# A change to a kernel

A Trainium2 kernel in raw Bass. Each change is traced through the code before it is run; then its result is given, and at the end why.

## The inputs

From the reference program:

~~~python
kernel_name = 'mk_gps_d4_gnn_r32_4ba3d9'
~~~

The reference program's inputs, by name, type and shape:

~~~text
x: float32 [3125, 256]
src: int32 [50000]
dst: int32 [50000]
edge_attr_128: float32 [50000, 128]
edge_type_2: int32 [50000]
L0_gnn_W1: float32 [256, 256]
L0_gnn_att_src1: float32 [4, 64]
L0_gnn_att_dst1: float32 [4, 64]
L0_gnn_b1: float32 [256]
L0_gnn_W2: float32 [256, 256]
L0_gnn_att_src2: float32 [4, 64]
L0_gnn_att_dst2: float32 [4, 64]
L0_gnn_b2: float32 [256]
L0_mix_Wq: float32 [256, 256]
L0_mix_bq: float32 [256]
L0_mix_Wk: float32 [256, 256]
L0_mix_bk: float32 [256]
L0_mix_Wv: float32 [256, 256]
L0_mix_bv: float32 [256]
L0_mix_Wfc: float32 [256, 256]
L0_mix_bfc: float32 [256]
L0_ffn_gate_w: float32 [256, 8]
L0_ffn_gate_b: float32 [8]
L0_ffn_W1: float32 [8, 256, 512]
L0_ffn_b1: float32 [8, 512]
L0_ffn_W2: float32 [8, 512, 256]
L0_ffn_b2: float32 [8, 256]
L1_gnn_W1: float32 [256, 256]
L1_gnn_W2: float32 [256, 256]
L1_mix_w_qkv: float32 [256, 768]
L1_mix_b_qkv: float32 [768]
L1_mix_kln_g: float32 [32]
L1_mix_kln_b: float32 [32]
L1_mix_vln_g: float32 [32]
L1_mix_vln_b: float32 [32]
L1_mix_w1: float32 [256, 256]
L1_mix_b1: float32 [256]
L1_mix_w2: float32 [256, 256]
L1_mix_b2: float32 [256]
L1_ffn_gate_w: float32 [256, 8]
L1_ffn_gate_b: float32 [8]
L1_ffn_w1: float32 [8, 256, 1024]
L1_ffn_b1: float32 [8, 1024]
L1_ffn_w2: float32 [8, 1024, 256]
L1_ffn_b2: float32 [8, 256]
L2_gnn_Wn: float32 [256, 256]
L2_gnn_bn: float32 [256]
L2_gnn_We: float32 [256, 128]
L2_gnn_be: float32 [256]
L2_gnn_attn: float32 [1, 1, 256]
L2_mix_W_qkv: float32 [256, 384]
L2_mix_W_out: float32 [128, 256]
L2_mix_b_out: float32 [256]
L2_ffn_gate_w: float32 [256, 16]
L2_ffn_gate_b: float32 [16]
L2_ffn_w1: float32 [16, 256, 512]
L2_ffn_b1: float32 [16, 512]
L2_ffn_w2: float32 [16, 512, 256]
L2_ffn_b2: float32 [16, 256]
L2_ffn_gamma: float32 [256]
L2_ffn_beta: float32 [256]
L3_gnn_Wk: float32 [2, 256, 256]
L3_gnn_Wq: float32 [2, 256, 256]
L3_gnn_Wv: float32 [2, 256, 256]
L3_gnn_Wa: float32 [2, 256, 256]
L3_gnn_Watt: float32 [2, 32, 2, 8, 8]
L3_gnn_Wmsg: float32 [2, 32, 2, 8, 8]
L3_gnn_pri: float32 [2, 32, 2]
L3_gnn_skip: float32 [2]
L3_mix_w_qkv: float32 [1536, 256]
L3_mix_w_out: float32 [256, 512]
L3_mix_b_out: float32 [256]
L3_ffn_router_w: float32 [8, 256]
L3_ffn_w1: float32 [8, 256, 256]
L3_ffn_b1: float32 [8, 256]
L3_ffn_w2: float32 [8, 256, 256]
L3_ffn_b2: float32 [8, 256]
~~~

## The kernel

This version passes the check below. Parts that the changes do not touch are left out, as marked.

~~~python
from contextlib import ExitStack
import concourse.bass as bass
from concourse import mybir
F32 = mybir.dt.float32
BF16 = mybir.dt.bfloat16
I32 = mybir.dt.int32
U32 = mybir.dt.uint32
ALU = mybir.AluOpType
ACT = mybir.ActivationFunctionType
AX = mybir.AxisListType
N, D, E = 3125, 256, 50000
P = 125
# ... lines 13 to 15 left out
TE = 416
# ... lines 17 to 29 left out
def later(i, n=2):
    return not isinstance(i, int) or i >= n
def piped(eng, count, stages, unroll=4):
    first = -(-(max(lag for lag, _ in stages) + unroll) // unroll) * unroll
    def step(i, u):
        for lag, body in stages:
            if not isinstance(i, int) or 0 <= i - lag < count:
# ... lines 37 to 45 left out
class Core:
# ... lines 47 to 49 left out
    def dram(self, name, shape, dt=F32):
        return self.nc.dram_tensor(name, shape, dt, kind="Internal").ap()
class Phase:
    def __init__(self, core, name):
        self.core, self.nc, self.name = core, core.nc, name
# ... lines 55 to 76 left out
    core.ident = keep.sb("ident", [128, 128])
    core.ones = keep.sb("ones", [128, 128])
    core.tri = keep.sb("tri", [128, 128])
    core.low = keep.sb("low", [128, 128])
    core.iota = keep.sb("iota", [128, 128])
    core.iotap = keep.sb("iotap", [128, 1])
    core.minusp = keep.sb("minusp", [128, 1])
# ... lines 84 to 99 left out
def sort_edges(core, keep):
    ins = core.ins
    core.e_src = keep.sb("e_src", [128, TE], I32)
    core.e_srct = keep.sb("e_srct", [128, TE], I32)
    core.e_row = keep.sb("e_row", [128, TE])
    core.e_loc = keep.sb("e_loc", [128, TE])
    core.e_first = keep.sb("e_first", [128, TE])
    core.t_dst = keep.sb("t_dst", [104, 4])
    core.t_open = keep.sb("t_open", [104, 4])
    core.e_ee = keep.sb("e_ee", [128, TE])
    core.e_blk = keep.sb("e_blk", [1, TE], I32)
    core.locrow = core.dram("locrow", (TE * 128,))
    core.locrow16 = core.dram("locrow16", (TE * 128,), BF16)
    core.resets = core.dram("resets", (2, TE, 128))
    core.chain = core.dram("chain", (3, 2 * TE))
# ... lines 115 to 121 left out
    with Phase(core, "prep") as keep2:
# ... lines 123 to 128 left out
        with Phase(core, "digits") as ph:
# ... lines 130 to 180 left out
            def _(act):
                for i in range(2):
                    act.wait_ge(turned, i + 1)
                    act.copy(rowsb[:, i, :, :], pt[:, :, :]).then_inc(rows_out, 1)
# ... lines 185 to 273 left out
        with Phase(core, "place") as ph:
# ... lines 275 to 283 left out
            stage = ph.sb("stage", [P, 4, G, 4], I32)
# ... lines 285 to 323 left out
            def _(v):
# ... lines 325 to 328 left out
                def hots(g, b):
                    v.wait_ge(rows_in[b % 2], 32 * (g // 2 + 1) if isinstance(g, int) else 16 * (g - b % 2 + 2))
                    if later(g, 4):
# ... lines 332 to 346 left out
                def run_on(j):
                    def body(g, b):
# ... lines 349 to 352 left out
                        if j or later(g, 1):
# ... lines 354 to 358 left out
                def score(g, b):
                    v.wait_ge(attr_in[b % 2], 16 * (g // 2 + 1) if isinstance(g, int) else 8 * (g - b % 2 + 2))
# ... lines 361 to 367 left out
                def place(g, b):
# ... lines 369 to 375 left out
                    if later(g, 4):
                        v.wait_ge(scat[b], G * 16 * (g // 4) if isinstance(g, int) else G * 4 * (g - b))
                    v.tensor_copy(pos[:, b, :], posf2[:, :])
                    v.tensor_copy(stage[:, b, :, 0:3], rec[:, bass.ds(g * G, G), 0:3])
                    v.tensor_scalar(stage[:, b, :, 3].bitcast(F32), ee[:, b, :], wea[:, 128:129], None, ALU.add)
# ... lines 381 to 384 left out
            def _(gp):
                def scatter(g, b):
                    gp.wait_ge(placed, g + 1)
                    gp.nop(nofuse=True)
                    for j in range(G):
                        gp.indirect_dma_start(recs, bass.IndirectOffsetOnAxis(ap=pos[:, b, j:j + 1].bitcast(U32), axis=0),
                                              stage[:, b, j, :], None).then_inc(scat[b], 16)
# ... lines 392 to 394 left out
    with Phase(core, "cols") as ph:
        R, J = 104, 4
# ... lines 397 to 524 left out
def edge_pass(core, name, kind, H, CT, acc, refs, crow, table, idx, look=None):
    nc = core.nc
    NCH, R, HT = TE // CT, CT * H, CT // 2
    W = table.shape[1]
    F = D if kind == "hgt" else 0
    X = F + D
    WO = D + H + (H if kind == "gat" else 0)
    QT = 1 if kind == "ee" else CT // 4
    LT = BF16 if kind == "gat" else F32
    with Phase(core, name) as ph:
        ix = ph.sb("ix", [128, 8, CT], I32)
        g = ph.sb("g", [128, 4, CT, max(F + WO, W)])
        here = ph.sb("here", [128, 2, CT, P + 1])
        stage = ph.sb("stage", [P + 1, 2, CT, WO])
# ... lines 539 to 547 left out
        if kind != "ee":
            hot = ph.sb("hot", [128, 2, CT * 128], LT)
            found = ph.psum("found", [128, 2, 512])
        if kind == "gat":
# ... lines 552 to 554 left out
        if kind == "ee":
# ... lines 556 to 560 left out
        s_kept = [ph.sem(f"kept{b}") for b in range(4)]
        s_hot, s_found, s_prod, s_raw, s_rows, s_top, s_back, s_x, s_ex, s_msg, s_here, s_out, s_staged, s_added = (
            ph.sem(n) for n in ("hot", "found", "prod", "raw", "rows", "top", "back", "x", "ex", "msg", "here", "out", "staged", "added"))
        block = ph.block()
        def every(k, b, n, per):
            return per * (k // n + 1) if isinstance(k, int) else per // n * (k - b % n + n)
        @block.gpsimd
        def _(gp):
            def indices(k, b):
                gp.tensor_copy(ix[:, b, :], idx[:, bass.ds(k * CT, CT)]).then_inc(s_ix, 1)
            def gather(k, b):
                if later(k, 4):
                    gp.wait_ge(s_out, CT * (k - 3))
                gp.wait_ge(s_ix, k + 1)
                gp.nop(nofuse=True)
                for j in range(CT):
                    gp.indirect_dma_start(g[:, b % 4, j, 0:W], None, table,
                                          bass.IndirectOffsetOnAxis(ap=ix[:, b, j:j + 1].bitcast(U32), axis=0)).then_inc(s_g[b % 4], 16)
            piped(gp, NCH, [(0, indices), (1, gather)], 8)
        @block.sync
        def _(sp):
            def load_masks(k, b):
                if later(k):
                    sp.wait_ge(s_top, k - 1)
                    sp.nop(nofuse=True)
                for i in range(2):
                    sp.dma_start(masks[:, b % 2, i, :], core.resets[i, bass.ds(k * CT, CT), :].unsqueeze(1).to_broadcast([CT, H, 128])
                                 ).then_inc(s_mask[b % 2], 16)
            def load_locs(k, b):
                if later(k):
                    sp.wait_ge(s_found, k - 1)
                sp.dma_start(hot[:, b % 2, :], (core.locrow16 if kind == "gat" else core.locrow)[bass.ds(k * CT * 128, CT * 128)].partition_broadcast(128)).then_inc(s_loc[b % 2], 16)
            def keep(h):
                def body(k, b):
                    sp.wait_ge(s_staged, CT * k + HT * (h + 1))
                    sp.dma_start(crow[bass.ds(k * CT + h * HT, HT), :].unsqueeze(0), stage[P:P + 1, b % 2, h * HT:h * HT + HT, 0:D + H]).then_inc(s_kept[h + 2 * (b % 2)], 16)
                return body
            piped(sp, NCH, ([(0, load_locs)] if kind != "ee" else []) + [(0, load_masks), (3, keep(0)), (3, keep(1))])
            for q in range(4):
                sp.wait_ge(s_kept[q], 8 * NCH)
        @block.tensor
        def _(pe):
            def find(k, b):
                pe.wait_ge(s_hot, k + 1)
                if isinstance(k, int) and k == 0:
                    pe.wait_ge(s_parts, 1)
                if later(k):
                    pe.wait_ge(s_raw, k - 1)
                for j in range(CT):
                    if j % 4 == 0:
                        blks = blocks_of(core, mybir.EngineType.PE, k * CT + j, 4)
                    mm = pe.matmul(found[:, b % 2, j * 3 * H:(j + 1) * 3 * H], hot[0:P, b % 2, 128 * j:128 * j + 128],
                                   parts[:, bass.ds(blks[j % 4], 1), :, :].rearrange("p o h s -> p (o h s)"), start=True, stop=True)
                mm.then_inc(s_found, 1)
            def queries(k, b):
                pe.wait_ge(s_hot, k + 1)
                blks = blocks_of(core, mybir.EngineType.PE, k * CT, CT)
                if later(k, 1):
                    pe.wait_ge(s_prod, k)
                for h in range(2):
                    for j in range(HT):
                        mm = pe.matmul(found[:, h, j * D:j * D + D], hot[0:P, b % 2, 128 * (h * HT + j):128 * (h * HT + j) + 128],
                                       look[:, bass.ds(blks[h * HT + j], 1), :].rearrange("p o c -> p (o c)"), start=True, stop=True)
                mm.then_inc(s_found, 1)
            def turn(k, b):
                pe.wait_ge(s_raw, k + 1)
                if later(k, 1):
                    pe.wait_ge(s_top, k)
                pe.transpose(rows[:, 0:128], raw[:, b % 2, :, :].rearrange("p t h -> p (t h)"), core.ident[:, :]).then_inc(s_rows, 1)
            def turn_back(k, b):
                pe.wait_ge(s_top, k + 1)
                if later(k, 1):
                    pe.wait_ge(s_x, k)
                pe.nop(nofuse=True)
                pe.transpose(back[:, 0:R], top[:, b % 2, :], core.ident[0:R, 0:R]).then_inc(s_back, 1)
            def total(h):
                def body(k, b):
                    if h == 0:
                        pe.wait_ge(s_here, QT * (k + 1))
                        if kind != "ee":
# ... lines 641 to 647 stand in the diff
                piped(pe, NCH, [(0, turn), (1, total(0)), (0, turn_back), (1, total(1))])
            elif kind == "gat":
                piped(pe, NCH, [(1, turn), (2, total(0)), (1, turn_back), (2, total(1)), (0, find)])
            else:
                piped(pe, NCH, [(2, total(0)), (2, total(1)), (1, turn), (0, queries), (1, turn_back)])
        @block.scalar
        def _(act):
            def one_hot(k, b):
                act.wait_ge(s_loc[b % 2], every(k, b, 2, 16))
                act.activation(hot[:, b % 2, :], hot[:, b % 2, :], ACT.Abs, bias=core.minusp[:, 0:1])
                act.drain()
                act.activation(hot[:, b % 2, :], hot[:, b % 2, :], ACT.Relu, bias=core.ones[:, 0:1], scale=-1.0).then_inc(s_hot, 1)
            def exponent(k, b):
                act.wait_ge(s_x, k + 1)
                to = ex[:, b % 2, :].unsqueeze(2) if kind == "ee" else g[:, b, :, X:X + H]
# ... lines 663 to 668 stand in the diff
                    for t in range(h * HT, h * HT + HT):
                        act.wait_ge(s_out, CT * k + t + 1)
                        act.copy(stage[:, b % 2, t, :], out[:, t % 4, 0:WO]).then_inc(s_staged, 1)
                return body
            if kind == "gat":
                piped(act, NCH, [(3, take(0)), (2, exponent), (3, take(1)), (0, one_hot)])
            elif kind == "hgt":
                piped(act, NCH, [(3, take(0)), (3, take(1)), (2, exponent), (0, one_hot)])
            else:
                piped(act, NCH, [(1, take(0)), (0, exponent), (1, take(1))])
        @block.vector
        def _(v):
            if kind == "gat":
                v.tensor_copy(parts[:, :, :, 0], look)
                v.drain()
                v.tensor_tensor(left[:, 0, :, :], look, parts[:, :, :, 0], ALU.subtract)
                v.drain()
                v.tensor_copy(parts[:, :, :, 1], left[:, 0, :, :])
                v.drain()
                v.tensor_tensor(left[:, 1, :, :], left[:, 0, :, :], parts[:, :, :, 1], ALU.subtract)
                v.drain()
                v.tensor_copy(parts[:, :, :, 2], left[:, 1, :, :]).then_inc(s_parts, 1)
            v.memset(acc[:, :, 0:WO], 0.0)
            v.drain()
            def score(k, b):
                v.wait_ge(s_g[b], every(k, b, 4, 16 * CT))
                if later(k):
                    v.wait_ge(s_back, k - 1)
                    v.wait_ge(s_x, k - 1)
                r = raw[:, b % 2, :, :]
                if kind == "gat":
                    v.wait_ge(s_found, k + 1)
                    v.tensor_reduce(sums[:, :, :], found[:, b % 2, 0:3 * R].rearrange("p (t h s) -> p t h s", h=H, s=3), AX.X, ALU.add)
                    v.drain()
                    v.tensor_tensor(sums[:, :, :], sums[:, :, :], g[:, b, :, D:D + H], ALU.add)
                    v.drain()
                    v.scalar_tensor_tensor(out=r, in0=sums[:, :, :], scalar=0.2, in1=sums[:, :, :], op0=ALU.mult, op1=ALU.max).then_inc(s_raw, 1)
                elif kind == "ee":
                    e = g[:, b, :, D + 1:D + 2]
                    v.tensor_tensor(e, e, core.e_ee[:, bass.ds(k * CT, CT)].unsqueeze(2), ALU.add)
                    v.drain()
                    v.scalar_tensor_tensor(out=r, in0=e, scalar=0.01, in1=e, op0=ALU.mult, op1=ALU.max).then_inc(s_raw, 1)
                else:
                    v.wait_ge(s_found, k + 1)
                    kw = g[:, b, :, 0:D]
                    v.tensor_tensor(kw, kw, found[:, :, :].rearrange("p h (t c) -> p (h t) c", c=D), ALU.mult).then_inc(s_prod, 1)
                    v.drain()
                    v.tensor_reduce(r, g[:, b, :, 0:D].rearrange("p t (h d) -> p t h d", h=H), AX.X, ALU.add).then_inc(s_raw, 1)
            def scan(k, b):
                v.wait_ge(s_rows, k + 1)
                v.wait_ge(s_mask[b % 2], every(k, b, 2, 32))
                if later(k):
                    v.wait_ge(s_back, k - 1)
                v.tensor_tensor_scan(fwd[:, :], masks[:, b % 2, 0, :], rows[:, 0:128], -BIG, ALU.add, ALU.max)
            def scan_back(k, b):
                v.drain()
                v.tensor_tensor_scan(top[:, b % 2, ::-1], masks[:, b % 2, 1, ::-1], fwd[:, ::-1], -BIG, ALU.add, ALU.max).then_inc(s_top, 1)
            def edges_here(q):
                def body(k, b):
                    if q == 0 and later(k):
                        v.wait_ge(s_out, CT * (k - 1))
                    v.tensor_tensor(here[:, b % 2, 4 * q:4 * q + 4, :], core.iota[:, 0:P + 1].unsqueeze(1).to_broadcast([128, 4, P + 1]),
                                    core.e_row[:, bass.ds(k * CT + 4 * q, 4)].unsqueeze(2).to_broadcast([128, 4, P + 1]), ALU.is_equal
                                    ).then_inc(s_here, 1)
                return body
            def half_here(q):
                def body(k, b):
                    if q == 0 and later(k):
                        v.wait_ge(s_out, CT * (k - 1))
                    ins = v.tensor_tensor(here[:, b % 2, HT * q:HT * q + HT, :], core.iota[:, 0:P + 1].unsqueeze(1).to_broadcast([128, HT, P + 1]),
                                          core.e_row[:, bass.ds(k * CT + HT * q, HT)].unsqueeze(2).to_broadcast([128, HT, P + 1]), ALU.is_equal)
                    if q == 1:
                        ins.then_inc(s_here, 1)
                return body
            def weighed_here(q):
                def body(k, b):
                    if q == 0:
                        v.wait_ge(s_ex, k + 1)
                        if later(k):
                            v.wait_ge(s_out, CT * (k - 1))
                    for t in (2 * q, 2 * q + 1):
                        ins = v.tensor_scalar(here[:, b % 2, t, :], core.iota[:, 0:P + 1], core.e_row[:, bass.ds(k * CT + t, 1)], ex[:, b % 2, t:t + 1],
                                              ALU.is_equal, ALU.mult)
                    if q == 3:
                        ins.then_inc(s_here, 1)
                return body
            def less(k, b):
                v.wait_ge(s_back, k + 1)
                if later(k):
                    v.wait_ge(s_ex, k - 1)
                if kind == "gat":
                    v.tensor_tensor(g[:, b, :, D + H:WO], backv, core.e_first[:, bass.ds(k * CT, CT)].unsqueeze(2).to_broadcast([128, CT, H]), ALU.mult)
                v.tensor_tensor(x[:, b % 2, :, :], raw[:, b % 2, :, :], backv, ALU.subtract).then_inc(s_x, 1)
                v.tensor_copy(refs[:, :, bass.ds(k, 1)].rearrange("r s o -> r (s o)"), top[:, b % 2, 0:128:127])
            def weigh(q):
                def body(k, b):
                    if q == 0:
                        v.wait_ge(s_ex, k + 1)
                    m = g[:, b, 4 * q:4 * q + 4, F:X].rearrange("p g (h d) -> p g h d", h=H)
                    v.tensor_tensor(m, m, g[:, b, 4 * q:4 * q + 4, X:X + H].unsqueeze(3).to_broadcast([128, 4, H, D // H]), ALU.mult).then_inc(s_msg, 1)
                return body
            blks = [None] * CT
            def add(t):
# ... lines 772 to 782 stand in the diff
                piped(v, NCH, [now(score), add(4), now(scan), add(5), now(scan_back), add(6), now(edges_here(0)), add(7), now(edges_here(1)),
                               add(0), now(less), add(1), now(weigh(0)), add(2), now(weigh(1)), add(3)])
            elif kind == "ee":
                piped(v, NCH, [now(score), add(4), now(scan), add(5), now(scan_back), add(6), now(less), add(7), now(weighed_here(0)), add(0),
                               now(weighed_here(1)), add(1), now(weighed_here(2)), add(2), now(weighed_here(3)), add(3)])
            else:
                piped(v, NCH, [now(score), add(0), now(half_here(0)), now(scan), add(1), now(scan_back), add(2), now(half_here(1)), now(less), add(3), now(weigh(0))])
def edge_join(core, name, H, CT, acc, refs, crow, tops):
    NCH, R, J = TE // CT, CT * H, 4
    WA = D + 2 * H
    WC = WA + (H + 1 if tops else 0)
    with Phase(core, name) as ph:
        rule = ph.sb("rule", [H, 3, 2 * TE])
        vals = ph.sb("vals", [H, 2 * TE])
        fwd = ph.sb("fwd", [H, 2 * TE])
        ref = ph.sb("ref", [H, 2 * TE + 1])
        fac = ph.sb("fac", [H, 2 * TE + 1])
        part = ph.sb("part", [104, J, WC])
        at = ph.sb("at", [104, NT, J])
        hot = ph.sb("hot", [104, 2, J, P])
        off = ph.sb("off", [104, NT])
        keep = ph.sb("keep", [P, 2])
        p_sel = ph.psum("p_sel", [H, 2, 512])
        p_fac = ph.psum("p_fac", [104, 3, J, H])
        p_out = ph.psum("p_out", [P, 2, 512])
        loaded, parts_in, sel, scaled, fac_ready, turned, hot_s, out_s, joined = (
            ph.sem(n) for n in ("loaded", "parts_in", "sel", "scaled", "fac_ready", "turned", "hot", "outs", "joined"))
        block = ph.block()
        @block.sync
        def _(sp):
            for i in range(3):
                sp.dma_start(rule[:, i, :], core.chain[i, :].partition_broadcast(H)).then_inc(loaded, 16)
            for j in range(J):
                sp.dma_start(part[:, j, 0:D + H], crow[104 * j:104 * j + 104, :]).then_inc(parts_in, 16)
        @block.tensor
        def _(pe):
            for s in range(2):
                for j in range(CT):
                    mm = pe.matmul(p_sel[:, s, j * NCH:j * NCH + NCH], core.ident[0:R, j * H:j * H + H], refs[:, s, :], start=True, stop=True)
            mm.then_inc(sel, 1)
            pe.wait_ge(fac_ready, 1)
            for i, (m, o) in enumerate(((fac, 1), (fac, 0)) + (((ref, 0),) if tops else ())):
                for j in range(J):
                    mm = pe.matmul(p_fac[:, i, j, :], m[:, 208 * j + o:208 * j + o + 207:2], core.ident[0:H, 0:H], start=True, stop=True)
            mm.then_inc(turned, 1)
            for t in range(NT):
                pe.wait_ge(hot_s, t + 1)
                if t >= 2:
                    pe.wait_ge(joined, t - 1)
                for j in range(J):
                    mm = pe.matmul(p_out[:, t % 2, 0:WC], hot[:, t % 2, j, :], part[:, j, :], start=(j == 0), stop=(j == J - 1))
                mm.then_inc(out_s, 1)
        @block.scalar
        def _(act):
            act.wait_ge(scaled, 1)
            act.activation(fac[:, 1:], fwd[:, :], ACT.Exp).then_inc(fac_ready, 1)
        @block.vector
        def _(v):
            v.memset(fac[:, 0:1], 0.0)
            v.memset(ref[:, 0:1], 0.0)
            v.tensor_scalar(off[:, :], core.iota[0:104, 0:NT], -float(P), None, ALU.mult)
            v.drain()
            v.tensor_tensor(at[:, :, :], core.t_dst[:, :].unsqueeze(1).to_broadcast([104, NT, J]), off[:, :].unsqueeze(2).to_broadcast([104, NT, J]), ALU.add)
            v.wait_ge(loaded, 48)
            v.wait_ge(sel, 1)
            for s in range(2):
                def woven(a):
                    return a.rearrange("h (k j s) -> h s j k", j=CT, s=2)[:, s, :, :]
                v.tensor_tensor(woven(vals[:, :]), p_sel[:, s, 0:TE].rearrange("h (j k) -> h j k", j=CT), woven(rule[:, 2, :]), ALU.add)
            v.drain()
            v.tensor_tensor_scan(fwd[:, :], rule[:, 0, :], vals[:, :], -BIG, ALU.add, ALU.max)
            v.drain()
            v.tensor_tensor_scan(ref[:, 2 * TE:0:-1], rule[:, 1, ::-1], fwd[:, ::-1], -BIG, ALU.add, ALU.max)
            v.drain()
            v.tensor_tensor(fwd[:, :], vals[:, :], ref[:, 1:], ALU.subtract)
            v.drain()
            v.sem_inc(scaled, 1)
            v.wait_ge(turned, 1)
            v.wait_ge(parts_in, 64)
            for j in range(J):
# ... lines 863 to 896 left out
def edge_sums(core, name, acc, table, idx):
    nc = core.nc
    with Phase(core, name) as ph:
# ... lines 900 to 905 left out
        s_here, s_out, s_added = ph.sem("here"), ph.sem("out"), ph.sem("added")
        block = ph.block()
        @block.gpsimd
        def _(gp):
            def indices(i, b):
                gp.tensor_copy(ix[:, b, :], idx[:, bass.ds(i * EG, EG)]).then_inc(s_ix, 1)
            def gather(i, b):
                if later(i, 4):
                    gp.wait_ge(s_out, EG * (i - 3))
# ... lines 915 to 921 left out
        def _(pe):
            def total(i, b):
                pe.wait_ge(s_here, i + 1)
                pe.wait_ge(s_g[b], 16 * EG * (i // 4 + 1) if isinstance(i, int) else 4 * EG * (i - b + 4))
                for j in range(EG):
                    if later(i, 1):
                        pe.wait_ge(s_added, EG * (i - 1) + j + 1)
                    pe.matmul(out[:, j, 0:D], here[:, b, j, :], g[:, b, j, :], start=True, stop=True).then_inc(s_out, 1)
            piped(pe, NG, [(1, total)])
        @block.vector
        def _(v):
            v.memset(acc[:, :, :], 0.0)
            v.drain()
            def edges_here(i, b):
                if later(i, 4):
                    v.wait_ge(s_out, EG * (i - 3))
# ... lines 938 to 941 left out
            def add_tile(j):
                def add(i, b):
                    if j == 0:
                        blks[:] = blocks_of(core, mybir.EngineType.DVE, i * EG, EG)
                    slot = acc[:, bass.ds(blks[j], 1), :].rearrange("p o c -> p (o c)")
                    v.wait_ge(s_out, EG * i + j + 1)
                    if j or later(i, 1):
                        v.wait_ge(s_added, EG * i + j)
                    v.tensor_tensor(slot, slot, out[:, j, 0:D], ALU.add).then_inc(s_added, 1)
# ... lines 951 to 980 left out
def normalize(core, name, src, dst, G=1, gain=None):
# ... lines 982 to 1043 left out
def project(core, name, src, w, M, use, bias=None, table=None):
    mode, dst = use
    cuts = [(c, min(c + 512, M)) for c in range(0, M, 512)]
    with Phase(core, name) as ph:
# ... lines 1048 to 1058 left out
        def _(pe):
            def turn(t, b):
                pe.wait_ge(s_rows, t + 1)
                if later(t):
# ... lines 1063 to 1066 left out
            def multiply(t, b):
                pe.wait_ge(s_xt, t + 1)
                if later(t):
# ... lines 1070 to 1076 left out
        def _(act):
            def lay(t, b):
                act.wait_ge(s_turn, t + 1)
                if later(t, 4):
                    act.wait_ge(s_mm, t - 3)
                act.copy(xt[:, b, :, :], ptv[:, b % 2, :, :]).then_inc(s_xt, 1)
            each(act, NT, lay, 4, peel=True)
        @block.vector
        def _(v):
            def stage(t, b):
                if later(t, 4):
# ... lines 1088 to 1092 left out
            def take(t, b):
                v.wait_ge(s_mm, t + 1)
                if mode == "pass" and later(t, 4):
                    v.wait_ge(s_stored[b], 4 * (t - b) if not isinstance(t, int) else 16 * (t // 4))
                if mode == "copy" and bias is None:
# ... lines 1098 to 1112 left out
            piped(v, NT, [(0, stage), (3, take)])
# ... lines 1114 to 1172 left out
def gat(core, name, src, g, W, att_src, att_dst, b):
    H, CT = 4, 8
    ins = core.ins
    th, crow = core.dram(f"{name}_th", (N, D + H)), core.dram(f"{name}_crow", (TE, D + H))
    with Phase(core, name) as ph:
# ... lines 1178 to 1181 left out
        with Phase(core, f"{name}_w") as pw:
# ... lines 1183 to 1185 left out
            project(core, f"{name}_h", src, w, D + 2 * H, ("copy", g), table=th)
# ... lines 1187 to 1229 left out
def gram(core, name, kv, K, left, right, out, sums=None):
    C = K // 128
    W = kv.shape[2]
    with Phase(core, name) as ph:
# ... lines 1234 to 1239 left out
        def _(pe):
            def product(t, b):
                pe.wait_ge(s_st, t + 1)
                first, end = isinstance(t, int) and t == 0, isinstance(t, int) and t == NT - 1
# ... lines 1244 to 1252 left out
        def _(v):
            def take(t, b):
                if later(t, 4):
# ... lines 1256 to 1335 left out
def linear_mix(core, name, src, dst, mode, K, W, scale, kv_w, q_t, out_w, kv_b=None, q_b=None, out_b=None, prepare=None, sums=False):
    C = K // 128
    with Phase(core, name) as ph:
        a = ph.sb("a", [128, 2, D])
        cvec = ph.sb("cvec", [P, D])
        with Phase(core, f"{name}_kvs") as pk:
# ... lines 1342 to 1360 left out
            with Phase(core, f"{name}_kv") as pv:
                kv = pv.sb("kv", [P, NT, 2 * K])
                with Phase(core, f"{name}_w") as pw:
                    w = weights(core, pw, "w", 2 * K, kv_w)
                    b = rowvec(core, pw, "b", 2 * K, *kv_b, parts=P) if kv_b is not None else None
                    project(core, f"{name}_project", src, w, 2 * K, ("copy", kv), bias=b)
# ... lines 1367 to 1392 left out
def moe(core, name, x, out, TOP, NE, F, gate_w, gate_b, w1, b1, w2, b2, func, weigh, capacity=None):
# ... lines 1394 to 1398 left out
    with Phase(core, name) as ph:
# ... lines 1400 to 1409 left out
        with Phase(core, f"{name}_route") as pr:
# ... lines 1411 to 1416 left out
            before = pr.sb("before", [P, NT + 1, NE])
# ... lines 1418 to 1429 left out
            with Phase(core, f"{name}_gate") as pg:
                gw = weights(core, pg, "gw", NE, gate_w)
                gb = rowvec(core, pg, "gb", NE, gate_b, parts=P) if gate_b is not None else None
                project(core, f"{name}_logits", x, gw, NE, ("copy", lg), bias=gb)
# ... lines 1434 to 1590 left out
        with Phase(core, f"{name}_experts") as pe_:
# ... lines 1592 to 1610 left out
            def _(sp):
                def load(t, b):
                    if later(t, 4):
# ... lines 1614 to 1619 left out
            def w_in(eng, t, b):
                eng.wait_ge(s_w[b], 48 * (t // 4 + 1) if isinstance(t, int) else 12 * (t - b + 4))
            @block.gpsimd
            def _(gp):
                def gather(t, b):
                    if later(t, 4):
# ... lines 1626 to 1632 left out
            def _(pe):
                def turn(t, b):
                    pe.wait_ge(s_x[b], 16 * (t // 4 + 1) if isinstance(t, int) else 4 * (t - b + 4))
                    if later(t):
# ... lines 1637 to 1640 left out
                def up(t, b):
                    w_in(pe, t, b)
                    pe.wait_ge(s_xt, t + 1)
                    if later(t):
# ... lines 1645 to 1650 left out
                def down(t, b):
                    pe.wait_ge(s_ht, t + 1)
                    if later(t):
# ... lines 1654 to 1659 left out
            def _(v):
                def lay(t, b):
                    v.wait_ge(s_turn, t + 1)
                    if later(t):
                        v.wait_ge(s_up, t - 1)
                    v.tensor_copy(xt[:, b % 2, :, :].rearrange("p k c -> p (k c)"), px[:, b % 2, 0:256]).then_inc(s_xt, 1)
                def result(t, b):
                    v.wait_ge(s_down, t + 1)
                    if later(t, 4):
                        v.wait_ge(s_o[b], 4 * (t - b) if not isinstance(t, int) else 16 * (t // 4))
# ... lines 1670 to 1675 left out
            def _(act):
                act.dma_start(b2s[:, :, :].rearrange("p e c -> p (e c)"), b2.rearrange("e c -> (e c)").partition_broadcast(128)).then_inc(s_b2, 16)
                def middle(t, b):
                    act.wait_ge(s_up, t + 1)
                    w_in(act, t, b)
                    if later(t):
# ... lines 1682 to 1692 left out
        with Phase(core, f"{name}_combine") as pc:
# ... lines 1694 to 1699 left out
            def _(gp):
                def gather(t, b):
                    if later(t, 4):
# ... lines 1703 to 1709 left out
            def _(v):
                def add(t, b):
                    v.wait_ge(s_in[b], 16 * TOP * (t // 4 + 1) if isinstance(t, int) else 4 * TOP * (t - b + 4))
# ... lines 1713 to 1746 left out
def layer1(core, x, xn):
# ... lines 1748 to 1750 left out
    with Phase(core, "l1") as ph:
        g = ph.sb("g", [P, NT, D])
        with Phase(core, "l1_w") as pw:
            w = weights(core, pw, "w", D, ins["L1_gnn_W2T"])
            project(core, "l1_rows", xn, w, D, ("copy", g), table=table)
# ... lines 1756 to 1762 left out
        with Phase(core, "l1_gain") as pg:
# ... lines 1764 to 1772 left out
            linear_mix(core, "l1_mix", xn, g, "copy", D, 32, 1.0 / N, ins["L1_mix_kv"], ins["L1_mix_WqT"], None,
# ... lines 1774 to 1776 left out
        with Phase(core, "l1_h") as ph2:
# ... lines 1778 to 1782 left out
            project(core, "l1_up", g, w, D, ("copy", h), bias=b1)
# ... lines 1784 to 1809 left out
def layer2(core, x, xn):
    ins = core.ins
    normalize(core, "l2_norm", x, xn)
    CT = 8
    table, crow = core.dram("l2_table", (N, D + 2)), core.dram("l2_crow", (TE, D + 1))
    with Phase(core, "l2") as ph:
# ... lines 1816 to 1818 left out
        with Phase(core, "l2_w") as pw:
# ... lines 1820 to 1828 left out
            project(core, "l2_rows", xn, w, D + 2, ("copy", acc), bias=b, table=table)
# ... lines 1830 to 1854 left out
def hgt(core, name, l, src, dst):
    ins = core.ins
    H, CT = 32, 4
    table, crow = core.dram(f"{name}_tkm", (N, 2, 2 * D)), core.dram(f"{name}_crow", (TE, D + H))
    with Phase(core, name) as ph:
# ... lines 1860 to 1902 left out
        with Phase(core, f"{name}_edges") as pe:
# ... lines 1904 to 1906 left out
            with Phase(core, f"{name}_q") as pq:
                q = pq.sb("q", [P, NT, D])
                with Phase(core, f"{name}_qw") as pw:
                    w = weights(core, pw, "w", D, ins["L3_gnn_Wq"][l])
                    project(core, f"{name}_qp", src, w, D, ("copy", q))
                edge_pass(core, f"{name}_ep", "hgt", H, CT, acc, refs, crow, table.rearrange("n t c -> (n t) c"), core.e_srct, look=q)
# ... lines 1913 to 1929 left out
def layer3(core, x, xn):
    ins = core.ins
    normalize(core, "l3_norm", x, xn)
    with Phase(core, "l3") as ph:
# ... lines 1934 to 1936 left out
        for l in range(2):
            hgt(core, f"l3_hgt{l}", l, x, x)
# ... lines 1939 to 1953 left out
    core = Core(nc, ins, out)
# ... lines 1955 to 1963 left out
def lay_out(i):
# ... lines 1965 to 1980 left out
    put["L1_mix_kv_b"], put["L1_mix_q_b"] = b[256:].copy(), b[:256].copy()
# ... lines 1982 to 1999 left out
def kernel(**inputs):
# ... lines 2001 to 2004 left out
    for name, a in lay_out(inputs).items():
        arrays[f"in_{name}"] = a
        ins[name] = nc.dram_tensor(f"in_{name}", a.shape, mybir.dt.from_np(a.dtype), kind="ExternalInput").ap()
    out = nc.dram_tensor("out", (N, D), F32, kind="ExternalOutput").ap()
    build(nc, ins, out)
    return _run(nc, [arrays], core_ids=[0]).results[0]["out"]
~~~

## The check

Each version is built for the chip and then run in the instruction-level simulator with its race detector on. The run must end, and the outputs must be finite and agree with the reference within bounds. A version can fail by a data race, a semaphore race, a deadlock, NaN or inf, wrong values, a read of memory that it has not written, or a refusal by the build. The simulator fills memory that was never written with NaN and refuses most reads of bytes that still belong to an earlier tile. The race detector takes semaphore waits and drains, with what follows from them, as order. Queue order serves between TensorE's matmuls and transposes, except in the row-tile case below; on another engine it does not order a compute instruction's write after an earlier compute instruction's read, whatever the distance. It also counts as data races, when nothing orders them, two engines on one PSUM bank and 32-partition quadrant, reads included; two matmuls from different row tiles of one tiling mode into one bank and quadrant; and two Pool instructions in which different Q7 cores both read or both write the same 16 partitions, the cores being counted from each operand's start partition. A wait on an engine's compute instruction covers its earlier compute instructions. Most reads of SBUF or PSUM bytes last written under another tensor's name are refused, padding included.

## Change 1, to the kernel above

~~~diff
--- before.py
+++ after.py
@@ -641,7 +641,7 @@
                             pe.wait_ge(s_msg, QT * (k + 1))
                     for t in range(h * HT, h * HT + HT):
                         if later(k, 1) or t >= 4:
-                            pe.wait_ge(s_staged, CT * k + t - 3)
+                            pe.wait_ge(s_added if kind == "hgt" else s_staged, CT * k + t - 3)
                         pe.matmul(out[:, t % 4, 0:WO], here[:, b % 2, t, :], g[:, b, t, F:F + WO], start=True, stop=True).then_inc(s_out, 1)
                 return body
             if kind == "ee":
@@ -663,6 +663,12 @@
                 act.activation(to, x[:, b % 2, :, :], ACT.Exp).then_inc(s_ex, 1)
             def take(h):
                 def body(k, b):
+                    if kind == "hgt":
+                        if later(k):
+                            act.wait_ge(s_kept[h + 2 * (b % 2)], every(k, b, 2, 16) - 16 if isinstance(k, int) else 8 * (k - b % 2))
+                        act.wait_ge(s_out, CT * k + HT * (h + 1))
+                        act.copy(stage[96:P + 1, b % 2, h * HT:h * HT + HT, :], out[96:P + 1, h * HT:h * HT + HT, 0:WO]).then_inc(s_staged, HT)
+                        return
                     if later(k):
                         act.wait_ge(s_kept[h + 2 * (b % 2)], every(k, b, 2, 16) - 16 if isinstance(k, int) else 8 * (k - b % 2))
                         act.wait_ge(s_added, CT * (k - 2) + HT * (h + 1))
@@ -772,11 +778,11 @@
                 def body(k, b):
                     if t % HT == 0:
                         blks[t:t + HT] = blocks_of(core, mybir.EngineType.DVE, k * CT + t, HT)
-                    v.wait_ge(s_staged, CT * k + t + 1)
+                    v.wait_ge(s_staged, CT * k + (HT * (t // HT + 1) if kind == "hgt" else t + 1))
                     if t or later(k, 1):
                         v.wait_ge(s_added, CT * k + t)
                     slot = acc[:, bass.ds(blks[t], 1), 0:WO].rearrange("p o c -> p (o c)")
-                    v.tensor_tensor(slot, slot, stage[0:P, b % 2, t, :], ALU.add).then_inc(s_added, 1)
+                    v.tensor_tensor(slot, slot, out[0:P, t, 0:WO] if kind == "hgt" else stage[0:P, b % 2, t, :], ALU.add).then_inc(s_added, 1)
                 return (2 if t >= HT and kind != "hgt" else 1), body
             now = lambda body: (0, body)
             if kind == "gat":
~~~

### Trace

1. The hunks in order.
 - PE `total`: for hgt the wait before reusing bank `out[:, t % 4]` moves from `s_staged` to `s_added`, same count.
 - ACT `take`: hgt gets its own body, with one copy per half of partitions 96 to 125 from `out` to `stage`, increment `HT`, and no `s_added` wait.
 - DVE `add`: hgt waits for the whole half in `s_staged` and reads `out[0:P, t, 0:WO]` from PSUM.
 - gat and ee keep their old text on every path.

2. hgt passes H=32, CT=4, so HT=2, QT=1, WO=288, F=256, NCH=104. `t` runs 0 to 3, so `t % 4 == t` and the new `out[.., h*HT:h*HT+HT, 0:WO]` names entries 0,1 or 2,3. The declaration of `out` is left out; 288 fp32 are 1152 bytes, within a 2 KiB bank. The old code already sliced `0:WO` and all P+1 rows of it.

3. Are the operands legal? The ACT copy starts at partition 96 on both sides with 30 rows, inside one quadrant. It reads fp32 from PSUM and writes SBUF. If the entries lie in separate banks it spans two; the Trainium skill's advanced details page says one instruction may read several PSUM banks. The DVE add has one PSUM input, `out`; `slot` is SBUF. The PSUM page limits VectorE to one PSUM tensor input, and that holds.

4. Can ACT and DVE meet on a bank? For k=0, `take(0)` waits `s_out` >= 2 and reads entries 0,1; `add(0)` and `add(1)` wait `s_staged` >= 2, which only that copy's completion supplies. `take(1)` reads entries 2,3 and `add(2)`, `add(3)` wait 4. While DVE reads entry 0, ACT may read 2,3: disjoint entries. For the next trip, `take(0)` at k=1 waits `s_out` >= 6, and the matmuls behind it waited for the k=0 adds.

5. Can PE overwrite early? At k=1, t=0 the wait is `s_added` >= 1: the add of entry 0 at k=0 has ended, and it waited for the ACT copy of that entry, so both readers are covered. t=3 waits 4. At k=103, t=3 the wait is 412, the total after k=102. At k=0 nothing was there before. Each `add` also waits for the previous one, so the counts come in order from DVE alone.

6. Does DVE see a finished matmul without a direct `s_out` wait? `s_staged` comes from a copy that waited `s_out` >= 4k+2(h+1), so the order follows through ACT.

7. Is `stage` still safe after the `s_added` wait went? DVE reads no `stage` in hgt. The only reader is `keep`, on row P=125, which the copy of 96:126 writes. `keep(h)` waits 4k+2(h+1): 2, 4 at k=0 and 414, 416 at k=103, met by increments of two. Rewriting the slot at k=2 waits `s_kept` >= 16 (8*2 in the dynamic form), the DMA of k=0 in that slot and half. Rows 0 to 95 are neither written nor read.

8. Does the new PE wait close a cycle? PE step i runs totals(i-2), turn(i-1), queries(i), turn_back(i-1). total(k) already waits `s_msg` >= k+1 from `weigh(0)` of k, which ends DVE step k. The adds of k-1 stand earlier in that same step. So `s_added` 4k is not asked for later than work already required.

9. Does the DVE's longer wait close one? `add(0)` of k runs in DVE step k+1 after score(k+1). It needs take(0) of k, at ACT step k+3, behind exponent(k) and one_hot(k+2). exponent(k) needs `less(k)`, DVE step k. one_hot(k+2) needs load_locs(k+2), which waits `s_found` >= k+1, queries(k). take(0) needs both matmuls of the half, PE step k+2, after turn_back(k) and queries(k+1); these need DVE step k and one_hot(k+1). Both totals run back to back with only adds of k-1 ahead of them. `take(1)` needs nothing newer. `s_kept` needs keep(k-2) in SP step k+1, behind load_masks(k+1), which waits `s_top` >= k, DVE step k-1. No edge returns to add(0) of k.

10. `then_inc(s_staged, HT)` raises a compute semaphore by 2. The overview lists compute increments as 1, while the Trainium skill does not say that a larger one is refused. The waits ask only even counts for hgt, so no wait is met midway. Whether the builder accepts 2 is a remaining uncertainty.

11. Values: DVE adds the same fp32 numbers from PSUM that the copy carried, and row 125 reaches `crow` as before. The forecast is a pass. The riskiest access is the DVE read of `out`, closed against ACT by the half-count `s_staged` wait and against PE by `s_added`.

Verdict before the run: it passes the check (chance of passing: 85 in 100).

### Result

The version passed the check. It also gave the right result on a Trainium2 chip.

## Why change 1 passed

A near version failed with a data race:

~~~text
PsumBankConflict: PSUM bank conflict (core 0): DVE READ(l3_hgt0_ep_out) and the earlier Activation READ(l3_hgt0_ep_out) both use PSUM bank 0, partitions 96-127, and nothing orders them: the earlier instruction is Activation instruction #3015 and engine DVE is only synchronized with Activation instructions through #3012.
Prior Instruction I-33536 : ACT TensorCopy out=[dt.float32@l3_hgt0_ep_stage_set+221184:[[2304, 30], [1, 576]]] in=[dt.float32@l3_hgt0_ep_out_set+196608:[[2048, 30], [512, 2], [1, 288]]]  update:S[l3_hgt0_ep_staged]+=2
[cut]
~~~

From that version to this one:

~~~diff
--- before.py
+++ after.py
@@ -642,7 +642,5 @@
                     for t in range(h * HT, h * HT + HT):
                         if later(k, 1) or t >= 4:
-                            pe.wait_ge(s_staged, CT * k + t - 3 if kind != "hgt" else CT * (k - 1) + HT * (t // HT + 1))
-                            if kind == "hgt":
-                                pe.wait_ge(s_added, CT * k + t - 3)
+                            pe.wait_ge(s_added if kind == "hgt" else s_staged, CT * k + t - 3)
                         pe.matmul(out[:, t % 4, 0:WO], here[:, b % 2, t, :], g[:, b, t, F:F + WO], start=True, stop=True).then_inc(s_out, 1)
                 return body
@@ -781,5 +779,5 @@
                     if t % HT == 0:
                         blks[t:t + HT] = blocks_of(core, mybir.EngineType.DVE, k * CT + t, HT)
-                    v.wait_ge(s_out if kind == "hgt" else s_staged, CT * k + t + 1)
+                    v.wait_ge(s_staged, CT * k + (HT * (t // HT + 1) if kind == "hgt" else t + 1))
                     if t or later(k, 1):
                         v.wait_ge(s_added, CT * k + t)
~~~

The new sharing is of PSUM `out`: ACT copies rows 96 to 125 to `stage` while DVE reads rows 0 to 124 of the same banks, so both touch partitions 96-127. Two engines reading one bank and quadrant collide; the check counts reads, and the PSUM page gives the same rule from measurement on trn2.

The line that keeps them apart is `v.wait_ge(s_staged, CT * k + (HT * (t // HT + 1) if kind == "hgt" else t + 1))`. At k=0 it asks 2 for t=0,1 and 4 for t=2,3, values that only the finished copy of that half supplies through `.then_inc(s_staged, HT)`.

The near version waited on `s_out` for hgt instead. That is satisfied by the matmul alone, so the DVE add and the ACT copy could run together. Its message names this pair: DVE READ and Activation READ of `l3_hgt0_ep_out`, bank 0, partitions 96-127, the ACT copy carrying `staged+=2`, with DVE synchronized only through #3012 and not #3015.

For PE, `s_added` at `CT * k + t - 3` now covers both readers, because each add follows the copy of its half. The near version had both waits there.

The trace in hindsight. The forecast was right. Step 4 decided it: the half-count `s_staged` wait puts each add after the copy of its two entries; step 5 carries that order to PE. Recounted, the values hold: 2 and 4 at k=0, `s_out` 6 and `s_added` 1 at k=1, 412 at k=103, t=3, and 414 and 416 for `keep`.

Steps 2 and 4 rested on the left-out declaration of `out`; the message's strides (512 elements between entries, 2048 per partition) show one bank per entry. Step 10's doubt about an increment of 2 is settled: the version built and passed, and gave the right result on the chip.

To carry over. When a copy through SBUF is replaced by a second engine reading the PSUM bank directly, check that its wait is on the first reader's completion and not only on the matmul's, since two reads of one bank and quadrant conflict.
